# A change to a kernel

A Trainium2 kernel in raw Bass. Each change is traced through the code before it is run; then its result is given, and at the end why.

## The inputs

From the reference program:

~~~python
kernel_name = 'mk_xattn_seq_d4_seqx_r8_68c3e7'
~~~

The reference program's inputs, by name, type and shape:

~~~text
x: float32 [32, 64, 256]
ctx_2048: float32 [32, 64, 256]
mask_1x1xSxS2_fc1: float32 [1, 1, 64, 64]
mask_Bx1xSxS2_ff1: float32 [32, 1, 64, 64]
mask_BxS2_ik0: int32 [32, 64]
L0_xattn_ln1_s: float32 [256]
L0_xattn_ln1_b: float32 [256]
L0_xattn_w_qkv: float32 [256, 768]
L0_xattn_b_qkv: float32 [768]
L0_xattn_w_ao: float32 [256, 256]
L0_xattn_b_ao: float32 [256]
L0_xattn_ln2_s: float32 [256]
L0_xattn_ln2_b: float32 [256]
L0_xattn_w_q: float32 [256, 256]
L0_xattn_b_q: float32 [256]
L0_xattn_w_kv: float32 [256, 512]
L0_xattn_b_kv: float32 [512]
L0_xattn_w_co: float32 [256, 256]
L0_xattn_b_co: float32 [256]
L0_xattn_ln3_s: float32 [256]
L0_xattn_ln3_b: float32 [256]
L0_xattn_w1: float32 [256, 1024]
L0_xattn_b1: float32 [1024]
L0_xattn_w2: float32 [1024, 256]
L0_xattn_b2: float32 [256]
L1_xattn_q_w: float32 [256, 256]
L1_xattn_q_b: float32 [256]
L1_xattn_kv_w: float32 [256, 512]
L1_xattn_kv_b: float32 [512]
L1_xattn_out_w: float32 [256, 256]
L1_xattn_out_b: float32 [256]
L1_xattn_postnorm_w: float32 [256]
L1_xattn_mlp_w1: float32 [256, 1024]
L1_xattn_mlp_b1: float32 [1024]
L1_xattn_mlp_w2: float32 [1024, 256]
L1_xattn_mlp_b2: float32 [256]
L2_xattn_ln1_scale: float32 [256]
L2_xattn_ln1_offset: float32 [256]
L2_xattn_wq1: float32 [256, 2048]
L2_xattn_bq1: float32 [2048]
L2_xattn_wk1: float32 [256, 2048]
L2_xattn_bk1: float32 [2048]
L2_xattn_wv1: float32 [256, 2048]
L2_xattn_bv1: float32 [2048]
L2_xattn_wo1: float32 [2048, 256]
L2_xattn_bo1: float32 [256]
L2_xattn_bias_k1: float32 [1, 1, 16, 128]
L2_xattn_bias_v1: float32 [1, 1, 16, 128]
L2_xattn_ln2_scale: float32 [256]
L2_xattn_ln2_offset: float32 [256]
L2_xattn_wq2: float32 [256, 2048]
L2_xattn_bq2: float32 [2048]
L2_xattn_wk2: float32 [256, 2048]
L2_xattn_bk2: float32 [2048]
L2_xattn_wv2: float32 [256, 2048]
L2_xattn_bv2: float32 [2048]
L2_xattn_wo2: float32 [2048, 256]
L2_xattn_bo2: float32 [256]
L2_xattn_bias_k2: float32 [1, 1, 16, 128]
L2_xattn_bias_v2: float32 [1, 1, 16, 128]
L2_xattn_ln_mlp_scale: float32 [256]
L2_xattn_ln_mlp_offset: float32 [256]
L2_xattn_w_fc1: float32 [256, 1024]
L2_xattn_b_fc1: float32 [1024]
L2_xattn_w_fc2: float32 [1024, 256]
L2_xattn_b_fc2: float32 [256]
L3_xattn_ln1_w: float32 [256]
L3_xattn_ln1_b: float32 [256]
L3_xattn_ln2_w: float32 [256]
L3_xattn_ln2_b: float32 [256]
L3_xattn_maa_x: float32 [256]
L3_xattn_maa_w1: float32 [256, 160]
L3_xattn_maa_w2: float32 [5, 32, 256]
L3_xattn_maa_stack: float32 [5, 256]
L3_xattn_time_decay: float32 [256]
L3_xattn_decay_w1: float32 [256, 64]
L3_xattn_decay_w2: float32 [64, 256]
L3_xattn_faaaa: float32 [32, 8]
L3_xattn_Wr: float32 [256, 256]
L3_xattn_Wk: float32 [256, 256]
L3_xattn_Wv: float32 [256, 256]
L3_xattn_Wg: float32 [256, 256]
L3_xattn_Wo: float32 [256, 256]
L3_xattn_gn_w: float32 [256]
L3_xattn_gn_b: float32 [256]
L3_xattn_ffn_maa_k: float32 [256]
L3_xattn_ffn_maa_r: float32 [256]
L3_xattn_ffn_Wk: float32 [256, 256]
L3_xattn_ffn_Wr: float32 [256, 256]
L3_xattn_ffn_Wv: float32 [256, 256]
~~~

## The kernel

This version passes the check below. Parts that the changes do not touch are left out, as marked.

~~~python
import numpy as np
from contextlib import ExitStack
import concourse.bass as bass
from concourse import mybir
F32 = mybir.dt.float32
I32 = mybir.dt.int32
ALU = mybir.AluOpType
ACT = mybir.ActivationFunctionType
AX = mybir.AxisListType
BATCH, SEQ, DIM = 32, 64, 256
P = 128
PER_TILE = P // SEQ
TILES = BATCH // PER_TILE
ROUNDS = TILES // 2
DC = DIM // P
HIDDEN = 4 * DIM
HC = HIDDEN // P
HEADS, HEAD = 16, 16
PAIRS = HEADS // 2
MASKED = 10000.0
MINUS_INF = -1.0e30
BANK = 512
# ... lines 23 to 39 stand in the diff
        def _(sp):
            for sem in semaphores:
                sp.sem_clear(sem)
LN_EPS = 1e-5
L0_WEIGHTS = {"l0_w_qkv": (DIM, 3 * DIM), "l0_w_ao": (DIM, DIM), "l0_w_q": (DIM, DIM), "l0_w_kv": (DIM, 2 * DIM),
              "l0_w_co": (DIM, DIM), "l0_w1": (DIM, HIDDEN), "l0_w2": (HIDDEN, DIM)}
COLS = {}
for _n in (1, 2, 3):
# ... lines 48 to 56 left out
ROWS = {"l0_b_ao": "L0_xattn_b_ao", "l0_b_co": "L0_xattn_b_co", "l0_b2": "L0_xattn_b2"}
# ... lines 58 to 104 left out
def decoder_layer(nc, x_in, ctx, self_mask, cross_mask, x_out, w, col, row, ident, parity):
    with ExitStack() as held:
# ... lines 107 to 112 left out
        x_tile = [sb(f"x_tile{s}", [P, DIM]) for s in range(2)]
# ... lines 114 to 136 left out
        res = [sb(f"res{s}", [P, DIM]) for s in range(2)]
# ... lines 138 to 143 left out
        x_loaded = [sem(f"x_loaded{s}") for s in range(2)]
# ... lines 145 to 176 left out
        res_b_ready = sem("res_b_ready")
        y_ready = sem("y_ready")
        hid_in_psum = sem("hid_in_psum")
        hid_ready = sem("hid_ready")
        wq = [w["l0_w_qkv"][:, :, 0:DIM], w["l0_w_q"][:, :, :]]
        wk = [w["l0_w_qkv"][:, :, DIM:2 * DIM], w["l0_w_kv"][:, :, 0:DIM]]
        wv = [w["l0_w_qkv"][:, :, 2 * DIM:3 * DIM], w["l0_w_kv"][:, :, DIM:2 * DIM]]
        wo = [w["l0_w_ao"], w["l0_w_co"]]
# ... lines 185 to 190 stand in the diff
            for b in range(PER_TILE):
                sp.dma_start(mask1[b * SEQ:(b + 1) * SEQ, :], self_mask).then_inc(mask1_loaded, 16)
            for s in range(2):
                sp.dma_start(x_tile[s][:], x_in[bass.ts(s, P), :]).then_inc(x_loaded[s], 16)
                sp.dma_start(c_tile[s][:], ctx[bass.ts(s, P), :]).then_inc(c_loaded[s], 16)
                sp.dma_start(mask2[s][:], cross_mask[bass.ts(s, P), :]).then_inc(mask2_loaded[s], 16)
                sp.sem_inc(stored[s], 16)
            def store(i, s):
# ... lines 199 to 201 left out
            with sp.Fori(0, ROUNDS - 1) as i:
                for s in range(2):
# ... lines 204 to 206 left out
                    sp.dma_start(x_tile[s][:], x_in[bass.ds(i * 2 * P + (s + 2) * P, P), :]).then_inc(x_loaded[s], 16)
# ... lines 208 to 216 left out
            for s in range(2):
                store(ROUNDS - 1, s)
            for s in range(2):
                sp.wait_ge(stored[s], 16 * (ROUNDS + 1))
        @block.gpsimd
        def _(pool):
            nc.gpsimd.memset(minus_half[:], -0.5).then_inc(set_up, 1)
            for s in range(2):
                nc.gpsimd.memset(vp[s][:], 0.0).then_inc(set_up, 1)
            pool.wait_ge(set_up, 3)
            for s in range(2):
                for e in range(2):
                    nc.gpsimd.memset(vp[s][e * SEQ:(e + 1) * SEQ, :, :, e, HEAD:HEAD + 1], 1.0).then_inc(set_up, 1)
            def inverse_deviation(i, n, s):
                pool.wait_ge(var_ready, count(i, 6, 2 * n + s))
                nc.gpsimd.tensor_tensor(rstd[s][:], var_eps[s][:], minus_half[:], ALU.pow).then_inc(rstd_ready, 1)
# ... lines 233 to 247 stand in the diff
                act.wait_ge(xT_ready, count(i, 6, 2 * n + s))
                for c in range(DC):
                    last = nc.scalar.activation(hT[s][:, c, :], ps_a[s][:, c * P:(c + 1) * P], ACT.Identity,
                                                bias=col(f"l0_ln{n + 1}_b", c), scale=col(f"l0_ln{n + 1}_s", c))
                last.then_inc(hT_ready, 1)
            def queries(i, a, s):
                act.wait_ge(qv_in_psum, count(i, 4, 2 * a + s))
                for c in range(DC):
                    last = nc.scalar.activation(qT[s][:, c, :], ps_b[s][:, c * P:(c + 1) * P], ACT.Identity,
                                                bias=col(f"l0_bq{a}", c), scale=1.0)
                last.then_inc(q_ready, 1)
            def values(i, a, s):
                for e in range(2):
                    half = slice(e * SEQ, (e + 1) * SEQ)
                    last = nc.scalar.activation(
                        vp[s][half, :, :, e, 0:HEAD],
                        ps_b[s][half, DIM:2 * DIM].rearrange("k (b h d) -> k b h d", b=PER_TILE, h=PAIRS), ACT.Copy)
                last.then_inc(v_ready, 1)
            def exponentials(i, a, s):
                act.wait_ge(shifted, count(i, 4, 2 * a + s))
                nc.scalar.activation(probs[s][:], probs[s][:], ACT.Exp).then_inc(p_ready, 1)
            def probs_transposed(i, a, s):
                act.wait_ge(pT_in_psum, count(i, 8, 4 * a + 2 * s))
                nc.scalar.activation(pT[s][:, 0:PAIRS // 2, :], ps_a[s][:].rearrange("k (h q) -> k h q", q=P),
                                     ACT.Copy).then_inc(pT_lo_ready, 1)
            def attended_transposed(i, a, s):
                act.wait_ge(aT_in_psum, count(i, 4, 2 * a + s))
                for c in range(DC):
                    last = nc.scalar.activation(aT[s][:, c, :], ps_b[s][:, c * P:(c + 1) * P], ACT.Identity,
                                                bias=col(f"l0_bv{a}", c), scale=1.0)
                last.then_inc(aT_ready, 1)
            def hidden(i, s):
                for half, bank in enumerate((ps_a[s], ps_b[s])):
                    act.wait_ge(hid_in_psum, count(i, 4, 2 * s + half))
                    for c in range(HC // 2):
                        h = half * (HC // 2) + c
                        last = nc.scalar.activation(hidT[s][:, h, :], bank[:, c * P:(c + 1) * P], ACT.Gelu_apprx_tanh,
# ... lines 285 to 307 stand in the diff
            def layer_norm(i, n, s, source):
                links.mark(nc.vector.bn_stats(stats[s][:], source[:]))
                links.wait(i)
                nc.vector.memset(pad[s][:], 0.0)
                links.mark(nc.vector.bn_aggr(mean_var[s][:], stats[s][:]))
                links.wait(i)
                nc.vector.tensor_scalar(var_eps[s][:], mean_var[s][:, 1:2], LN_EPS, None, ALU.add).then_inc(var_ready, 1)
                dve.wait_ge(rstd_ready, count(i, 6, 2 * n + s))
                nc.vector.tensor_scalar(xn[s][:], source[:], mean_var[s][:, 0:1], rstd[s][:], ALU.subtract, ALU.mult
                                        ).then_inc(xn_ready, 1)
            def context_transposed(i, s):
                dve.wait_ge(cT_in_psum, count(i, 2, s))
                nc.vector.tensor_copy(cT[s][:], ps_b[s][:, 0:DIM].rearrange("f (c t) -> f c t", c=DC)
                                      ).then_inc(cT_ready, 1)
            def keys(i, a, s):
                dve.wait_ge(k_in_psum, count(i, 4, 2 * a + s))
                for c in range(DC):
                    for e in range(2):
                        last = nc.vector.tensor_scalar(kT[s][:, c, e, :], ps_a[s][:, c * P:(c + 1) * P],
                                                       col(f"l0_bk{a}", c), parity[:, e:e + 1], ALU.add, ALU.mult)
                last.then_inc(k_ready, 1)
            def mask_scores(i, a, s):
                mask, bias = (mask1, bias1) if a == 0 else (mask2[s], bias2[s])
                if a == 1:
                    dve.wait_ge(mask2_loaded[s], count(i, 1, 0) * 16)
                    links.mark(nc.vector.tensor_scalar(bias[:], mask[:], 1.0, MASKED, ALU.subtract, ALU.mult))
# ... lines 334 to 340 left out
            def shift_scores(i, a, s):
                bias = bias1 if a == 0 else bias2[s]
# ... lines 343 to 345 left out
                links.mark(nc.vector.tensor_tensor(flat, flat, bias[:].unsqueeze(1).to_broadcast([P, HEADS, SEQ]), ALU.add))
# ... lines 347 to 351 left out
            def probs_transposed(i, a, s):
                dve.wait_ge(pT_in_psum, count(i, 8, 4 * a + 2 * s + 1))
                nc.vector.tensor_copy(pT[s][:, PAIRS // 2:, :], ps_b[s][:].rearrange("k (h q) -> k h q", q=P)
                                      ).then_inc(pT_hi_ready, 1)
            def normalise(i, a, s):
                dve.wait_ge(o_in_psum, count(i, 4, 2 * a + s))
                o = ps_a[s][:, 0:HEADS * (HEAD + 1)].rearrange("q (h d) -> q h d", d=HEAD + 1)
                links.mark(nc.vector.reciprocal(inv_sum[s][:].unsqueeze(2), o[:, :, HEAD:HEAD + 1]))
                links.wait(i)
                nc.vector.tensor_tensor(att[s][:].rearrange("q (h d) -> q h d", d=HEAD), o[:, :, 0:HEAD],
                                        inv_sum[s][:].unsqueeze(2).to_broadcast([P, HEADS, HEAD]), ALU.mult
                                        ).then_inc(att_ready, 1)
            def add_residual(i, n, s):
                dve.wait_ge(y_in_psum, count(i, 6, 2 * n + s))
                dve.wait_ge(res_b_ready, count(i, 6, 2 * n + s))
                y = ps_a[s][:, 0:DIM]
                if n < 2:
                    nc.vector.tensor_tensor(res[s][:], y, res_b[s][:], ALU.add).then_inc(res_ready, 1)
                    dve.wait_ge(res_ready, count(i, 4, 2 * n + s))
                else:
                    dve.wait_ge(stored[s], (i + 1) * 16)
                    nc.vector.tensor_tensor(y_out[s][:], y, res_b[s][:], ALU.add).then_inc(y_ready, 1)
            for b in range(1):
# ... lines 375 to 407 stand in the diff
                pe.wait_ge(xn_ready, count(i, 6, 2 * n + s))
                for c in range(DC):
                    last = nc.tensor.transpose(ps_a[s][:, c * P:(c + 1) * P], xn[s][:, c * P:(c + 1) * P], ident)
                last.then_inc(xT_ready, 1)
            def context(i, s):
                pe.wait_ge(c_loaded[s], count(i, 1, 0) * 16)
                for c in range(DC):
                    last = nc.tensor.transpose(ps_b[s][:, c * P:(c + 1) * P], c_tile[s][:, c * P:(c + 1) * P], ident)
                last.then_inc(cT_in_psum, 1)
            def project(i, a, s):
# ... lines 418 to 438 left out
            def scores(i, a, s):
# ... lines 440 to 462 left out
            def attend(i, a, s):
# ... lines 464 to 479 left out
            def project_out(i, a, s):
# ... lines 481 to 485 left out
            def mlp_up(i, s):
# ... lines 487 to 493 left out
                    last.then_inc(hid_in_psum, 1)
            def mlp_down(i, s):
                for half in range(2):
                    pe.wait_ge(hid_ready, count(i, 4, 2 * s + half))
                    for c in range(HC // 2):
                        h = half * (HC // 2) + c
                        last = nc.tensor.matmul(ps_a[s][:, 0:DIM], hidT[s][:, h, :], w2[:, h, :],
# ... lines 501 to 521 stand in the diff
    with ExitStack() as held:
        semaphores, running = [], ExitStack()
        def sb(name, shape, dtype=F32):
            return held.enter_context(nc.sbuf_tensor("l1_" + name, shape, dtype))
        def sem(name):
            semaphores.append(held.enter_context(nc.semaphore("l1_" + name)))
            return semaphores[-1]
        x_tile = [sb(f"x_tile{s}", [P, DIM]) for s in range(2)]
        c_tile = [sb(f"c_tile{s}", [P, DIM]) for s in range(2)]
        mask = [sb(f"mask{s}", [P, SEQ], I32) for s in range(2)]
        bias = [sb(f"bias{s}", [P, 2 * SEQ]) for s in range(2)]
# ... lines 533 to 551 left out
        res = [sb(f"res{s}", [P, DIM]) for s in range(2)]
# ... lines 553 to 559 left out
        x_loaded = [sem(f"x_loaded{s}") for s in range(2)]
# ... lines 561 to 605 left out
        def _(sp):
# ... lines 607 to 611 left out
            for s in range(2):
                sp.dma_start(x_tile[s][:], x_in[bass.ts(s, P), :]).then_inc(x_loaded[s], 16)
# ... lines 614 to 620 left out
            with sp.Fori(0, ROUNDS - 1) as i:
                for s in range(2):
# ... lines 623 to 625 left out
                    sp.dma_start(x_tile[s][:], x_in[bass.ds(i * 2 * P + (s + 2) * P, P), :]).then_inc(x_loaded[s], 16)
# ... lines 627 to 635 left out
            for s in range(2):
                store(ROUNDS - 1, s)
            for s in range(2):
                sp.wait_ge(stored[s], 16 * (ROUNDS + 1))
        @block.gpsimd
        def _(pool):
            nc.gpsimd.memset(minus_half[:], -0.5).then_inc(set_up, 1)
            for s in range(2):
                nc.gpsimd.memset(v[s][:, :, :, HEAD:HEAD + 1], 1.0).then_inc(set_up, 1)
                nc.gpsimd.memset(bias[s][:, SEQ:], 0.0).then_inc(set_up, 1)
            pool.wait_ge(set_up, 5)
            with pool.Fori(0, ROUNDS) as i:
                for s in range(2):
                    pool.wait_ge(bias_ready, count(i, 2, s))
                    pool.wait_ge(x_loaded[s], count(i, 1, 0) * 16)
                    nc.gpsimd.tensor_tensor(res_b[s][:], x_tile[s][:], row["l1_out_b"], ALU.add).then_inc(res_b_ready, 1)
                    nc.gpsimd.tensor_tensor(final_b[s][:], x_tile[s][:], row["l1_mlp_b2"], ALU.add).then_inc(final_b_ready, 1)
# ... lines 653 to 656 left out
        def _(act):
# ... lines 658 to 661 left out
            def normed_transposed(i, s):
                act.wait_ge(xT_ready, count(i, 2, s))
                for c in range(DC):
                    last = nc.scalar.activation(hT[s][:, c, :], ps_a[s][:, c * P:(c + 1) * P], ACT.Identity,
                                                bias=0.0, scale=col("l1_postnorm_w", c))
                last.then_inc(hT_ready, 1)
            def queries(i, s):
                act.wait_ge(q_in_psum, count(i, 2, s))
                for c in range(DC):
                    last = nc.scalar.activation(qT[s][:, c, :], ps_b[s][:, c * P:(c + 1) * P], ACT.Identity,
                                                bias=col("l1_bq", c), scale=1.0)
                last.then_inc(q_ready, 1)
            def values(i, s):
                act.wait_ge(v_in_psum, count(i, 2, s))
                nc.scalar.activation(v[s][:, :, :, 0:HEAD].rearrange("k b h d -> k (b h) d"),
                                     ps_s[:, 2 + s, :].rearrange("k (m d) -> k m d", d=HEAD), ACT.Copy).then_inc(v_ready, 1)
            def exponentials(i, s):
                act.wait_ge(shifted, count(i, 2, s))
                nc.scalar.activation(probs[s][:], probs[s][:], ACT.Exp).then_inc(p_ready, 1)
            def probs_transposed(i, s):
                for half in range(2):
                    act.wait_ge(pT_in_psum, count(i, 8, 4 * s + 2 * half))
                    nc.scalar.activation(pT[s][:, 8 * half:8 * half + 4, :], ps_a[s][:].rearrange("k (h q) -> k h q", q=P),
                                         ACT.Copy).then_inc(pT_lo_ready, 1)
            def attended_transposed(i, s):
                act.wait_ge(aT_in_psum, count(i, 2, s))
                for c in range(DC):
                    last = nc.scalar.activation(aT[s][:, c, :], ps_b[s][:, c * P:(c + 1) * P], ACT.Identity,
                                                bias=col("l1_bv", c), scale=1.0)
                last.then_inc(aT_ready, 1)
            def hidden(i, s):
                for half, bank in enumerate((ps_a[s], ps_b[s])):
                    act.wait_ge(hid_in_psum, count(i, 4, 2 * s + half))
                    for c in range(HC // 2):
                        h = half * (HC // 2) + c
                        last = nc.scalar.activation(hidT[s][:, h, :], bank[:, c * P:(c + 1) * P], ACT.Gelu_apprx_tanh,
                                                    bias=col("l1_b1", h), scale=1.0)
                    last.then_inc(hid_ready, 1)
            act.wait_ge(set_up, 5)
            with act.Fori(0, ROUNDS) as i:
                for s in range(2):
                    latents_transposed(i, s)
                for s in range(2):
                    queries(i, s)
                    values(i, s)
                for s in range(2):
                    exponentials(i, s)
                for s in range(2):
                    probs_transposed(i, s)
                for s in range(2):
                    attended_transposed(i, s)
                for s in range(2):
                    normed_transposed(i, s)
                for s in range(2):
                    hidden(i, s)
        @block.vector
        def _(dve):
            links = Links(vector_step, dve, VECTOR_LINKS)
            def rms_norm(i, s):
                links.mark(nc.vector.bn_stats(stats[s][:], res[s][:]))
# ... lines 722 to 731 left out
                nc.vector.tensor_scalar(xn[s][:], res[s][:], rstd[s][:], None, ALU.mult).then_inc(xn_ready, 1)
            def context_transposed(i, s):
                dve.wait_ge(cT_in_psum, count(i, 2, s))
                nc.vector.tensor_copy(srcT[s][:, :, :, 0, :].rearrange("f c b t -> f (c b) t"),
                                      ps_b[s][:, 0:DIM].rearrange("f (m t) -> f m t", t=SEQ)).then_inc(cT_ready, 1)
            def keys(i, s):
                dve.wait_ge(k_in_psum, count(i, 2, s))
                for c in range(DC):
                    for e in range(2):
                        last = nc.vector.tensor_scalar(kT[s][:, c, e, :], ps_a[s][:, c * 2 * P:(c + 1) * 2 * P],
                                                       col("l1_bk", c), parity[:, e:e + 1], ALU.add, ALU.mult)
                last.then_inc(k_ready, 1)
            def mask_bias(i, s):
                dve.wait_ge(mask_loaded[s], count(i, 1, 0) * 16 * PER_TILE)
                nc.vector.tensor_scalar(bias[s][:, 0:SEQ], mask[s][:], 0.0, MINUS_INF, ALU.is_equal, ALU.mult).then_inc(bias_ready, 1)
            def mask_scores(i, s):
                dve.wait_ge(bias_ready, count(i, 2, s))
                dve.wait_ge(s_in_psum, count(i, 2, s))
                for g in range(4):
                    last = nc.vector.scalar_tensor_tensor(
                        out=probs[s][:, g, :, :], in0=ps_s[:, g, :].rearrange("q (h k) -> q h k", k=2 * SEQ),
                        scalar=scale, in1=bias[s][:].unsqueeze(1).to_broadcast([P, 2 * DC, 2 * SEQ]),
                        op0=ALU.mult, op1=ALU.add)
                last.then_inc(s_masked, 1)
            def shift_scores(i, s):
                dve.wait_ge(s_masked, count(i, 2, s))
                flat = probs[s][:].rearrange("q g h k -> q (g h) k")
                links.mark(nc.vector.tensor_reduce(row_max[s][:], flat, AX.X, ALU.max))
                links.wait(i)
                nc.vector.tensor_tensor(flat, flat, row_max[s][:].unsqueeze(2).to_broadcast([P, HEADS, 2 * SEQ]),
                                        ALU.subtract).then_inc(shifted, 1)
            def probs_transposed(i, s):
                for half in range(2):
                    dve.wait_ge(pT_in_psum, count(i, 8, 4 * s + 2 * half + 1))
                    nc.vector.tensor_copy(pT[s][:, 8 * half + 4:8 * half + 8, :], ps_b[s][:].rearrange("k (h q) -> k h q", q=P)
                                          ).then_inc(pT_hi_ready, 1)
            def normalise(i, s):
# ... lines 769 to 775 left out
            def add_residual(i, n, s):
                dve.wait_ge(y_in_psum, count(i, 4, 2 * n + s))
                y = ps_a[s][:, 0:DIM]
                if n == 0:
                    dve.wait_ge(res_b_ready, count(i, 2, s))
                    nc.vector.tensor_tensor(res[s][:], y, res_b[s][:], ALU.add).then_inc(res_ready, 1)
# ... lines 782 to 787 left out
            with dve.Fori(0, ROUNDS) as i:
                for s in range(2):
                    mask_bias(i, s)
                for s in range(2):
                    context_transposed(i, s)
                for s in range(2):
                    keys(i, s)
                for s in range(2):
                    mask_scores(i, s)
                    shift_scores(i, s)
                for s in range(2):
                    probs_transposed(i, s)
                for s in range(2):
                    normalise(i, s)
                for s in range(2):
                    add_residual(i, 0, s)
                for s in range(2):
                    rms_norm(i, s)
                for s in range(2):
                    add_residual(i, 1, s)
            links.check()
        @block.tensor
        def _(pe):
            def latents(i, s):
                pe.wait_ge(bias_ready, count(i, 2, s))
                pe.wait_ge(x_loaded[s], count(i, 1, 0) * 16)
                for c in range(DC):
                    last = nc.tensor.transpose(ps_a[s][:, c * P:(c + 1) * P], x_tile[s][:, c * P:(c + 1) * P], ident)
                last.then_inc(lT_in_psum, 1)
            def normed(i, s):
                pe.wait_ge(xn_ready, count(i, 2, s))
                for c in range(DC):
                    last = nc.tensor.transpose(ps_a[s][:, c * P:(c + 1) * P], xn[s][:, c * P:(c + 1) * P], ident)
                last.then_inc(xT_ready, 1)
            def context(i, s):
                pe.wait_ge(c_loaded[s], count(i, 1, 0) * 16)
                for c in range(DC):
                    last = nc.tensor.transpose(ps_b[s][:, c * P:(c + 1) * P], c_tile[s][:, c * P:(c + 1) * P], ident)
                last.then_inc(cT_in_psum, 1)
            def project(i, s):
# ... lines 828 to 846 left out
            def scores(i, s):
# ... lines 848 to 871 left out
            def attend(i, s):
# ... lines 873 to 888 left out
            def project_out(i, s):
# ... lines 890 to 894 left out
            def mlp_up(i, s):
# ... lines 896 to 903 left out
            def mlp_down(i, s):
# ... lines 905 to 912 left out
            with pe.Fori(0, ROUNDS) as i:
                for s in range(2):
                    latents(i, s)
                    context(i, s)
                for stage in (project, scores, transpose_probs, attend, transpose_attended, project_out, normed):
                    for s in range(2):
                        stage(i, s)
                for s in range(2):
                    mlp_up(i, s)
                for s in range(2):
                    mlp_down(i, s)
        running.close()
        cleared(nc, semaphores)
class Normed:
    def __init__(self, nc, sb, sem, x_tile, ps_x, scale_of, bias_of, ident):
        self.nc, self.x_tile, self.ps_x, self.scale_of, self.bias_of, self.ident = nc, x_tile, ps_x, scale_of, bias_of, ident
# ... lines 929 to 936 left out
        self.x_loaded = sem("x_loaded")
        self.norm_step = sem("norm_step")
# ... lines 939 to 943 left out
    def variances(self, dve, r):
        nc = self.nc
        dve.wait_ge(self.x_loaded, count(r, 1, 0) * 16)
        for u in range(2):
            nc.vector.bn_stats(self.stats[u][:], self.x_tile[:, u, :]).then_inc(self.norm_step, 1)
        for u in range(2):
            dve.wait_ge(self.norm_step, count(r, 4, u))
            nc.vector.memset(self.pad[u][:], 0.0)
            nc.vector.bn_aggr(self.mean_var[u][:], self.stats[u][:]).then_inc(self.norm_step, 1)
        for u in range(2):
            dve.wait_ge(self.norm_step, count(r, 4, 2 + u))
# ... lines 955 to 961 left out
    def normalised(self, dve, r):
        for u in range(2):
            dve.wait_ge(self.rstd_ready, count(r, 2, u))
            self.nc.vector.tensor_scalar(self.xn[:, u, :], self.x_tile[:, u, :], self.mean_var[u][:, 0:1], self.rstd[u][:],
# ... lines 966 to 973 left out
    def scaled(self, act, r):
        act.wait_ge(self.xT_in_psum, count(r, 1, 0))
        for c in range(DC):
            last = self.nc.scalar.activation(self.hT[:, c, :], self.ps_x[:, c * 2 * P:(c + 1) * 2 * P], ACT.Identity,
                                             bias=self.bias_of(c), scale=self.scale_of(c))
        last.then_inc(self.hT_ready, 1)
def wide_attention(nc, a, x_in, ctx, x_out, w, weights_loaded, col, row, ident, prefetch=None):
    with ExitStack() as held:
# ... lines 982 to 994 left out
        x_tile = sb("x_tile", [P, 2, DIM])
# ... lines 996 to 1017 left out
        norm = Normed(nc, sb, sem, x_tile, ps_x, lambda c: col(f"l2_ln{a}_s", c), lambda c: col(f"l2_ln{a}_b", c), ident)
        hT = norm.hT
        x_loaded, c_loaded, stored = norm.x_loaded, sem("c_loaded"), sem("stored")
# ... lines 1021 to 1051 left out
        def rounds(engine, body):
            with engine.Fori(0, ROUNDS - 1) as i:
                body(i, True)
            body(ROUNDS - 1, False)
        block = running.enter_context(nc.Block())
        @block.sync
        def _(sp):
            sp.dma_start(c_tile[:], rows_of(ctx, 0)).then_inc(c_loaded, 16)
            sp.dma_start(x_tile[:], rows_of(x_in, 0)).then_inc(x_loaded, 16)
# ... lines 1061 to 1063 left out
            with sp.Fori(0, ROUNDS - 1) as i:
# ... lines 1065 to 1070 left out
                sp.dma_start(x_tile[:], rows_of(x_in, i * ROUND + ROUND)).then_inc(x_loaded, 16)
# ... lines 1072 to 1074 left out
            sp.wait_ge(y_ready, 2 * ROUNDS)
            sp.dma_start(rows_of(x_out, (ROUNDS - 1) * ROUND), y_out[:]).then_inc(stored, 16)
            sp.wait_ge(stored, 16 * (ROUNDS + 1))
        @block.gpsimd
        def _(pool):
# ... lines 1080 to 1103 left out
            def body(i, more):
                pool.wait_ge(sums_read, count(i, 1, 0))
                for u in range(2):
                    nc.gpsimd.tensor_tensor(res_b[:, u, :], x_tile[:, u, :], row[f"l2_bo{a + 1}"], ALU.add).then_inc(res_b_ready, 1)
# ... lines 1108 to 1116 left out
        def _(act):
            def queries(i, h):
                act.wait_ge(q_in_psum, per_head(i, h))
                nc.scalar.activation(qT[:], ps_q[:, 0:ROUND], ACT.Identity, bias=col(f"l2_bq{a + 1}", h), scale=1.0
                                     ).then_inc(q_ready, 1)
            def values(i, g, u):
                act.wait_ge(v_in_psum, value_event(i, g, u))
                nc.scalar.activation(v[g % 2][u][:], ps_v[:], ACT.Copy).then_inc(v_ready, 1)
            def exponentials(i, h):
                for u in range(2):
                    act.wait_ge(shift_ready, per_head_tile(i, h, u))
                    nc.scalar.activation(probs[u][:], probs[u][:], ACT.Exp, bias=shift[u][:], scale=scale,
                                         accum_out=row_sum[u][:]).then_inc(exp_ready, 1)
# ... lines 1130 to 1136 left out
            def body(i, more):
                for h in range(HEADS + 1):
                    if h > 0:
                        exponentials(i, h - 1)
                    if h < HEADS:
                        queries(i, h)
                        g, r = divmod(h, 4)
                        if r % 2 and g < 3:
                            values(i, g + 1, r // 2)
# ... lines 1146 to 1150 left out
                if more:
                    for u in range(2):
                        values(i + 1, 0, u)
            norm.scaled(act, 0)
            for u in range(2):
                values(0, 0, u)
            rounds(act, body)
        @block.vector
        def _(dve):
            links = Links(vector_step, dve, L2_VECTOR_LINKS)
            def context(r):
                dve.wait_ge(cT_in_psum, count(r, 1, 0))
                nc.vector.tensor_copy(cT[:].rearrange("f c t -> f (c t)"), ps_v[:]).then_inc(cT_ready, 1)
            def keys(i, h):
                dve.wait_ge(k_in_psum, per_head(i, h))
                nc.vector.tensor_scalar(kT[:, :, 0:P], ps_k[:, 0:ROUND].rearrange("d (u k) -> d u k", u=2),
                                        col(f"l2_bk{a + 1}", h), None, ALU.add).then_inc(k_ready, 1)
# ... lines 1168 to 1180 left out
            def normalise(i, h):
                for u in range(2):
                    dve.wait_ge(exp_ready, per_head_tile(i, h, u))
                    links.mark(nc.vector.reciprocal(inv_sum[u][:], row_sum[u][:]))
                    links.wait(i)
                    nc.vector.tensor_scalar(probs[u][:], probs[u][:], inv_sum[u][:], None, ALU.mult).then_inc(p_ready, 1)
            def probs_transposed(i, h):
                dve.wait_ge(pT_in_psum, per_head(i, h))
                nc.vector.tensor_copy(pT[:].rearrange("k u q -> k (u q)"), ps_p[:, 0:ROUND]).then_inc(pT_ready, 1)
            def add_residual(i):
# ... lines 1191 to 1198 left out
            def body(i, more):
                links.begin()
                for h in range(HEADS + 1):
                    if h > 0:
                        maxima(i, h - 1)
                    if h == HEADS and more:
                        context(i + 1)
                    if h > 0:
                        normalise(i, h - 1)
                    if h < HEADS:
                        keys(i, h)
                    if h > 0:
                        probs_transposed(i, h - 1)
# ... lines 1212 to 1216 left out
                add_residual(i)
            norm.variances(dve, 0)
            norm.normalised(dve, 0)
            context(0)
# ... lines 1221 to 1230 left out
            links.check()
        @block.tensor
        def _(pe):
            def context(r):
                pe.wait_ge(c_loaded, count(r, 1, 0) * 16)
                for c in range(DC):
                    for u in range(2):
                        last = nc.tensor.transpose(ps_v[:, c * ROUND + u * P:c * ROUND + (u + 1) * P],
                                                   c_tile[:, u, c * P:(c + 1) * P], ident)
                last.then_inc(cT_in_psum, 1)
            def project(ps, weights, h, moving, ready):
# ... lines 1242 to 1245 left out
            def values(i, g, u):
# ... lines 1247 to 1255 left out
            def scores(i, h):
# ... lines 1257 to 1268 left out
            def attend(i, h):
# ... lines 1270 to 1277 left out
            def project_out(i, h):
# ... lines 1279 to 1295 left out
            def body(i, more):
                pe.wait_ge(norm.hT_ready, count(i, 1, 0))
                for h in range(HEADS):
                    project(ps_q, wq, h, hT, q_in_psum)
                    project(ps_k, wk, h, cT, k_in_psum)
                    if h >= 2:
                        project_out(i, h - 2)
# ... lines 1303 to 1305 left out
                    if r % 2 and g < 3:
                        values(i, g + 1, r // 2)
                    scores(i, h)
                    if h >= 1:
                        attend(i, h - 1)
                if more:
                    context(i + 1)
                    norm.transposed(pe, i + 1)
                project_out(i, HEADS - 2)
                transpose_probs(i, HEADS - 1)
                if more:
                    values(i + 1, 0, 0)
                attend(i, HEADS - 1)
                learned_value(i)
                if more:
                    values(i + 1, 0, 1)
                project_out(i, HEADS - 1)
                add_learned_value(i)
            context(0)
            norm.transposed(pe, 0)
            for u in range(2):
                values(0, 0, u)
# ... lines 1328 to 1335 left out
def wide_mlp(nc, x_in, x_out, w, col, row, ident, prefetch=None):
    with ExitStack() as held:
# ... lines 1338 to 1344 left out
        x_tile = sb("x_tile", [P, 2, DIM])
# ... lines 1346 to 1350 left out
        norm = Normed(nc, sb, sem, x_tile, ps_x, lambda c: col("l2_ln2_s", c), lambda c: col("l2_ln2_b", c), ident)
        x_loaded, stored = norm.x_loaded, sem("stored")
# ... lines 1353 to 1360 left out
        def rounds(engine, body):
            with engine.Fori(0, ROUNDS - 1) as i:
                body(i, True)
            body(ROUNDS - 1, False)
        block = running.enter_context(nc.Block())
        @block.sync
        def _(sp):
            sp.dma_start(x_tile[:], rows_of(x_in, 0)).then_inc(x_loaded, 16)
# ... lines 1369 to 1371 left out
            with sp.Fori(0, ROUNDS - 1) as i:
# ... lines 1373 to 1375 left out
                sp.dma_start(x_tile[:], rows_of(x_in, i * ROUND + ROUND)).then_inc(x_loaded, 16)
# ... lines 1377 to 1379 left out
            sp.wait_ge(y_ready, 2 * ROUNDS)
            sp.dma_start(rows_of(x_out, (ROUNDS - 1) * ROUND), y_out[:]).then_inc(stored, 16)
            sp.wait_ge(stored, 16 * (ROUNDS + 1))
        @block.gpsimd
        def _(pool):
# ... lines 1385 to 1387 left out
            def body(i, more):
                pool.wait_ge(sums_read, count(i, 1, 0))
                for u in range(2):
                    nc.gpsimd.tensor_tensor(res_b[:, u, :], x_tile[:, u, :], row["l2_b_fc2"], ALU.add).then_inc(res_b_ready, 1)
# ... lines 1392 to 1395 left out
        def _(act):
            def body(i, more):
                for j in range(4):
                    act.wait_ge(hid_in_psum, count(i, 4, j))
                    for c in range(2):
                        last = nc.scalar.activation(hidT[:, 2 * j + c, :], ps_hid[j][:, c * ROUND:(c + 1) * ROUND], ACT.Gelu,
                                                    bias=col("l2_b_fc1", 2 * j + c), scale=1.0)
# ... lines 1403 to 1408 left out
        def _(dve):
            def add_residual(i):
# ... lines 1411 to 1418 left out
            def body(i, more):
# ... lines 1420 to 1423 left out
                add_residual(i)
# ... lines 1425 to 1454 left out
def recurrent_layer(nc, x_in, ctx, x_out, w, col, ident, select, head_of):
    with ExitStack() as held:
# ... lines 1457 to 1465 left out
        x_tile = sb("x_tile", [P, 2, DIM])
# ... lines 1467 to 1494 left out
        res = sb("res", [P, 2, DIM])
# ... lines 1496 to 1502 left out
        x_loaded, rows_loaded, state_loaded, stored = (sem(n) for n in ("x_loaded", "rows_loaded", "state_loaded", "stored"))
# ... lines 1504 to 1547 left out
        def _(sp):
            def load_x(b0):
                sp.dma_start(x_tile[:], rows_of(x_in, b0 * SEQ)).then_inc(x_loaded, 16)
# ... lines 1551 to 1563 left out
            with sp.Fori(0, ROUNDS - 1) as i:
# ... lines 1565 to 1576 left out
            sp.wait_ge(y_ready, ROUNDS)
            sp.dma_start(rows_of(x_out, (ROUNDS - 1) * ROUND), y_out[:]).then_inc(stored, 16)
            sp.wait_ge(stored, 16 * (ROUNDS + 1))
        @block.gpsimd
        def _(pool):
# ... lines 1582 to 1585 left out
            def inverse_deviation(i, n, u):
                pool.wait_ge(var_ready, count(i, 4, 2 * n + u))
                nc.gpsimd.tensor_tensor(rstd[u][:], var_eps[u][:], minus_half[:], ALU.pow).then_inc(rstd_ready, 1)
            with pool.Fori(0, ROUNDS) as i:
                for u in range(2):
                    inverse_deviation(i, 0, u)
# ... lines 1592 to 1602 left out
                for u in range(2):
                    inverse_deviation(i, 1, u)
# ... lines 1605 to 1607 left out
        def _(act):
            links = Links(scalar_step, act, L3_SCALAR_LINKS)
            def normed_transposed(i, n, ps):
                act.wait_ge(xT_in_psum, count(i, 2, n))
                for c in range(DC):
                    last = nc.scalar.activation(xnT[n][:, c, :, 1:], ps[:, c * ROUND:(c + 1) * ROUND].rearrange(
                        "f (b t) -> f b t", t=SEQ), ACT.Identity, bias=col(f"l3_ln{n + 1}_b", c), scale=col(f"l3_ln{n + 1}_w", c))
                last.then_inc(xnT_ready, 1)
# ... lines 1616 to 1618 left out
            with act.Fori(0, ROUNDS) as i:
# ... lines 1620 to 1624 left out
                normed_transposed(i, 0, ps_m[0])
# ... lines 1626 to 1634 left out
                for c in range(DC):
                    last = nc.scalar.activation(rate[:, c, :], ps_j[1][:, c * ROUND:(c + 1) * ROUND], ACT.Exp,
                                                bias=col("l3_time_decay", c), scale=1.0)
# ... lines 1638 to 1648 left out
                for c in range(DC):
                    last = nc.scalar.activation(kk[:, c, :], ps_m[0][:, c * ROUND:(c + 1) * ROUND], ACT.Identity,
                                                bias=col("l3_gn_b", c), scale=col("l3_gn_w", c))
                last.then_inc(attT_ready, 1)
                normed_transposed(i, 1, ps_m[2])
# ... lines 1654 to 1657 left out
            links.check()
        @block.vector
        def _(dve):
            links = Links(vector_step, dve, L3_VECTOR_LINKS)
            def layer_norm(i, n, u, source):
# ... lines 1663 to 1685 left out
            with dve.Fori(0, ROUNDS) as i:
                dve.wait_ge(x_loaded, one(i) * 16)
                for u in range(2):
                    layer_norm(i, 0, u, x_tile)
# ... lines 1690 to 1710 left out
                for c in range(DC):
                    for q in range(HEAD8 // 2):
# ... lines 1713 to 1720 left out
                        for d in range(2):
                            run = s[c][:, 2 * q + d].rearrange("p b t -> p (b t)")
                            last = nc.vector.tensor_tensor_scan(run, wT[:, c].rearrange("p b t -> p (b t)"), run, 0.0,
# ... lines 1724 to 1726 left out
                    run = s[c][:].rearrange("p d b t -> p d (b t)")
                    nc.vector.tensor_tensor(run, run, rT[:, c, :].unsqueeze(1).to_broadcast([P, HEAD8, ROUND]), ALU.mult
# ... lines 1729 to 1763 left out
                links.mark(nc.vector.tensor_tensor(res[:].rearrange("p u d -> p (u d)"), ps_m[1][:],
                                                   x_tile[:].rearrange("p u d -> p (u d)"), ALU.add))
                links.wait(i)
                for u in range(2):
                    layer_norm(i, 1, u, res)
# ... lines 1769 to 1778 left out
                nc.vector.scalar_tensor_tensor(out=y_out[:], in0=part_y[:], scalar=0.5, in1=res[:], op0=ALU.mult, op1=ALU.add
                                               ).then_inc(y_ready, 1)
            links.check()
        @block.tensor
        def _(pe):
# ... lines 1784 to 1799 left out
            with pe.Fori(0, ROUNDS) as i:
# ... lines 1801 to 1940 left out
def laid_out(inputs):
# ... lines 1942 to 1961 left out
    out["cols"] = np.concatenate([a[name].reshape(-1)[first:first + n].reshape(-1, P).T for name, first, n in COLS.values()], 1)
    out["rows"] = np.concatenate([a[name].reshape(-1) for name in ROWS.values()])[None]
# ... lines 1964 to 1976 left out
~~~

## The check

Each version is built for the chip and then run in the instruction-level simulator with its race detector on. The run must end, and the outputs must be finite and agree with the reference within bounds. A version can fail by a data race, a semaphore race, a deadlock, NaN or inf, wrong values, a read of memory that it has not written, or a refusal by the build. The simulator fills memory that was never written with NaN and refuses most reads of bytes that still belong to an earlier tile. The race detector takes semaphore waits and drains, with what follows from them, as order. Queue order serves between TensorE's matmuls and transposes, except in the row-tile case below; on another engine it does not order a compute instruction's write after an earlier compute instruction's read, whatever the distance. It also counts as data races, when nothing orders them, two engines on one PSUM bank and 32-partition quadrant, reads included; two matmuls from different row tiles of one tiling mode into one bank and quadrant; and two Pool instructions in which different Q7 cores both read or both write the same 16 partitions, the cores being counted from each operand's start partition. A wait on an engine's compute instruction covers its earlier compute instructions. Most reads of SBUF or PSUM bytes last written under another tensor's name are refused, padding included.

## Change 1, to the kernel above

~~~diff
--- before.py
+++ after.py
@@ -23,17 +23,40 @@
 class Links:
     def __init__(self, sem, engine, per_round):
         self.sem, self.engine, self.per_round, self.n = sem, engine, per_round, 0
-    def begin(self):
-        self.n = 0
+    def begin(self, n=0):
+        self.n = n
     def mark(self, instruction):
         self.n += 1
         return instruction.then_inc(self.sem, 1)
     def wait(self, i):
         self.engine.wait_ge(self.sem, i * self.per_round + self.n)
-    def check(self):
-        assert self.n == self.per_round, f"links per round: {self.n}, stated {self.per_round}"
+    def check(self, ahead=0):
+        n = self.n - ahead
+        assert n == self.per_round, f"links per round: {n}, stated {self.per_round}"
 def count(i, per_round, k):
     return i * per_round + k + 1
+def skewed(engine, lag, *stages, links=None):
+    n = len(stages)
+    def run(k, i, s):
+        for step in stages[k]:
+            step(i, s)
+    for k in range(lag):
+        run(k, 0, 0)
+    ahead = links.n if links else 0
+    with engine.Fori(0, ROUNDS - 1) as i:
+        for k in range(n):
+            if k + lag < n:
+                run(k + lag, i, 0)
+            else:
+                run(k + lag - n, i + 1, 0)
+            run(k, i, 1)
+    if links:
+        links.check(ahead)
+        links.begin(ahead)
+    for k in range(n):
+        if k + lag < n:
+            run(k + lag, ROUNDS - 1, 0)
+        run(k, ROUNDS - 1, 1)
 def cleared(nc, semaphores):
     with nc.Block() as block:
         @block.sync
@@ -185,6 +208,7 @@
         w1, w2 = w["l0_w1"], w["l0_w2"]
         scale = HEAD ** -0.5
         VECTOR_LINKS = 26
+        LAG = 3
         block = running.enter_context(nc.Block())
         @block.sync
         def _(sp):
@@ -233,15 +257,13 @@
             def residual_with_bias(n, s, source, bias):
                 nc.gpsimd.tensor_tensor(res_b[s][:], source[:], row[bias], ALU.add).then_inc(res_b_ready, 1)
             pool.wait_ge(set_up, 7)
-            with pool.Fori(0, ROUNDS) as i:
-                for s in range(2):
-                    inverse_deviation(i, 0, s)
-                for s in range(2):
-                    residual_with_bias(0, s, x_tile[s], "l0_b_ao")
-                for n, bias in ((1, "l0_b_co"), (2, "l0_b2")):
-                    for s in range(2):
-                        inverse_deviation(i, n, s)
-                        residual_with_bias(n, s, res[s], bias)
+            def norm_step(n):
+                return lambda i, s: inverse_deviation(i, n, s)
+            def residual(n):
+                return lambda i, s: residual_with_bias(n, s, x_tile[s] if n == 0 else res[s], ("l0_b_ao", "l0_b_co", "l0_b2")[n])
+            skewed(pool, LAG,
+                   (norm_step(0),), (residual(0),), (), (), (), (), (), (norm_step(1), residual(1)),
+                   (), (), (), (), (), (), (norm_step(2), residual(2)), (), (), ())
         @block.scalar
         def _(act):
             def normed_transposed(i, n, s):
@@ -285,23 +307,12 @@
                                                     bias=col("l0_b1", h), scale=1.0)
                     last.then_inc(hid_ready, 1)
             act.wait_ge(set_up, 7)
-            with act.Fori(0, ROUNDS) as i:
-                for a in range(2):
-                    for s in range(2):
-                        normed_transposed(i, a, s)
-                    for s in range(2):
-                        queries(i, a, s)
-                        values(i, a, s)
-                    for s in range(2):
-                        exponentials(i, a, s)
-                    for s in range(2):
-                        probs_transposed(i, a, s)
-                    for s in range(2):
-                        attended_transposed(i, a, s)
-                for s in range(2):
-                    normed_transposed(i, 2, s)
-                for s in range(2):
-                    hidden(i, s)
+            def attention(a):
+                of = lambda step: lambda i, s: step(i, a, s)
+                return (tuple(map(of, steps)) for steps in (
+                    (normed_transposed,), (queries, values), (exponentials,), (probs_transposed,), (), (attended_transposed,), ()))
+            skewed(act, LAG,
+                   (), *attention(0), *attention(1), (lambda i, s: normed_transposed(i, 2, s),), (hidden,), ())
         @block.vector
         def _(dve):
             links = Links(vector_step, dve, VECTOR_LINKS)
@@ -375,33 +386,19 @@
                 dve.wait_ge(mask1_loaded, 16 * PER_TILE)
                 nc.vector.tensor_scalar(bias1[:], mask1[:], 1.0, MASKED, ALU.subtract, ALU.mult).then_inc(vector_set_up, 1)
                 dve.wait_ge(vector_set_up, 1)
-            with dve.Fori(0, ROUNDS) as i:
-                for a in range(2):
-                    for s in range(2):
-                        if a == 0:
-                            dve.wait_ge(x_loaded[s], count(i, 1, 0) * 16)
-                            layer_norm(i, 0, s, x_tile[s])
-                        else:
-                            layer_norm(i, 1, s, res[s])
-                    if a == 0:
-                        for s in range(2):
-                            context_transposed(i, s)
-                    for s in range(2):
-                        keys(i, a, s)
-                    for s in range(2):
-                        mask_scores(i, a, s)
-                        shift_scores(i, a, s)
-                    for s in range(2):
-                        probs_transposed(i, a, s)
-                    for s in range(2):
-                        normalise(i, a, s)
-                    for s in range(2):
-                        add_residual(i, a, s)
-                for s in range(2):
-                    layer_norm(i, 2, s, res[s])
-                for s in range(2):
-                    add_residual(i, 2, s)
-            links.check()
+            def first_norm(i, s):
+                dve.wait_ge(x_loaded[s], count(i, 1, 0) * 16)
+                layer_norm(i, 0, s, x_tile[s])
+            def attention(a):
+                def residual_and_norm(i, a, s):
+                    add_residual(i, a, s)
+                    layer_norm(i, a + 1, s, res[s])
+                of = lambda step: lambda i, s: step(i, a, s)
+                return (tuple(map(of, steps)) for steps in (
+                    (keys,), (mask_scores, shift_scores), (probs_transposed,), (normalise,), (), (residual_and_norm,)))
+            skewed(dve, LAG,
+                   (first_norm,), (context_transposed,), *attention(0), (), *attention(1),
+                   (), (), (lambda i, s: add_residual(i, 2, s),), links=links)
         @block.tensor
         def _(pe):
             def normed(i, n, s):
@@ -501,21 +498,13 @@
                                                 start=(h == 0), stop=(h == HC - 1))
                 last.then_inc(y_in_psum, 1)
             pe.wait_ge(set_up, 7)
-            with pe.Fori(0, ROUNDS) as i:
-                for a in range(2):
-                    for s in range(2):
-                        normed(i, a, s)
-                        if a == 0:
-                            context(i, s)
-                    for stage in (project, scores, transpose_probs, attend, transpose_attended, project_out):
-                        for s in range(2):
-                            stage(i, a, s)
-                for s in range(2):
-                    normed(i, 2, s)
-                for s in range(2):
-                    mlp_up(i, s)
-                for s in range(2):
-                    mlp_down(i, s)
+            def attention(a):
+                of = lambda step: lambda i, s: step(i, a, s)
+                return (tuple(map(of, steps)) for steps in (
+                    (project,), (scores,), (transpose_probs,), (attend,), (transpose_attended,), (project_out,)))
+            skewed(pe, LAG,
+                   (), (lambda i, s: normed(i, 0, s), context), *attention(0), (lambda i, s: normed(i, 1, s),), *attention(1),
+                   (lambda i, s: normed(i, 2, s),), (mlp_up,), (mlp_down,))
         running.close()
         cleared(nc, semaphores)
 def resampler_layer(nc, x_in, ctx, key_mask, x_out, w, col, row, ident, parity):
~~~

### Trace

1. The hunks, in order.
 - `Links.begin(n=0)`, `check(ahead=0)`: the Python counter behind `vector_step` waits.
 - `skewed(engine, lag, *stages, links=None)`: new emitter. It runs slot 0 `lag` stages ahead of slot 1 and wraps slot 0 into round `i + 1`.
 - `LAG = 3` in layer 0.
 - Pool: the `Fori` becomes `skewed` over `rstd`, `res_b`; semaphores `rstd_ready`, `res_b_ready`.
 - ScalarE: `hT`, `qT`, `vp`, `probs`, `pT`, `aT`, `hidT`; banks `ps_a[s]`, `ps_b[s]`.
 - VectorE: the same with `links=links`; `VECTOR_LINKS` stays 26.
 - TensorE: the same; scores and projections in `ps_a`, `ps_b` and whatever bank scores use.

2. Stage counts. Pool: (norm0), (res0), five empty, (norm1,res1) as index 7 if the empties are counted: `(norm_step(0),), (residual(0),), (), (), (), (), (), (norm_step(1), ...)`. Indices 0, 1, 2-6, 7; then six empties 8-13, norm2 at 14, then three empties 15-17. Total 18.
 ScalarE: index 0 empty, attention(0) seven entries 1-7, attention(1) 8-14, normed2 at 15, hidden 16, empty 17. Total 18.
 VectorE: 0 first_norm, 1 context, attention(0) six entries 2-7, empty 8, attention(1) 9-14, empties 15, 16, add_residual 17. Total 18.
 TensorE: 0 empty, 1 normed0+context, 2-7 attention(0), 8 normed1, 9-14 attention(1), 15 normed2, 16 up, 17 down. Total 18. All agree, so every engine uses the same skew.

3. ScalarE placement: attention(0) is normed 1, (queries, values) 2, exp 3, probs 4, empty 5, attended 6, empty 7. TensorE: project 2, scores 3, transpose_probs 4, attend 5, transpose_attended 6, project_out 7. VectorE: keys 2, mask 3, probs 4, normalise 5, empty 6, residual 7. Within one stage the chain is PE to ACT/DVE; exponentials of stage 3 feed PE stage 4. The generators returned by `attention` are unpacked with `*`, and `a` is bound by closure per call, so no late binding arises. Inside `residual_and_norm(i, a, s)` the parameter shadows `a`, and `of` passes it.

4. Emission order. Prologue: stages 0, 1, 2 of s0, round 0. Loop for k=0..17: slot 0 at k+3 (round i) while k<15, else slot 0 at k-15 (round i+1); then slot 1 at k. Slot 0 order over time: 0-2, then 3-17, then 0-2 of the next round: each stage of each round once, ascending. Final round: k=0..14 gives slot 0 stages 3-17, slot 1 all 18. Every stage runs ROUNDS = 8 times per slot (TILES 16, ROUNDS 8), with the loop doing 7.

5. The counts are the issue: can a shared semaphore's increments come in another order than the stated indices? `xn_ready` uses `count(i, 6, 2 * n + s)`, with events n0s0, n0s1, n1s0, n1s1, n2s0, n2s1 as 1..6. With skew, slot 0 norms are emitted at: VectorE stage 0, 7 and 14 for n=0, 1, 2. Times on slot 0 (position k = stage-3): -3, 4, 11, next round 15. Slot 1: 0, 7, 14. Order: s0n0 (-3), s1n0 (0), s0n1 (4), s1n1 (7), s0n2 (11), s1n2 (14), next s0n0 (15). Strict alternation, so the indices hold for one norm per seven stages.

6. General rule: an event at stage p for slot 0 falls at p-3, slot 1 at p. For one attention-step semaphore, stages p and p+7: p-3, p, p+4, p+7, next p+15. Alternates: period 4 counts hold (`qv_in_psum`, `shifted`, `aT_in_psum`, `k_in_psum`, `o_in_psum`). `pT_in_psum` has period 8 with two increments per stage, lo then hi, `4a+2s`, and holds likewise. `y_in_psum`: PE stages 7, 14, 17: 4, 7, 11, 14, then slot 0 at 14, slot 1 at 17, next round 22. At k=14 slot 0 runs stage 17 first, `run(k + lag...)` precedes `run(k, i, 1)`, so slot 0's y n=2 (fifth in index, count 5) is emitted before slot 1's stage 14 project_out a=1 (count 4). The event order is s0n0, s1n0, s0n1, s0n2, s1n1, s1n2. The indices are `2n+s` : s1n1 is 3, s0n2 is 4. These are swapped.

7. Test the swap on VectorE. `add_residual` waits `dve.wait_ge(y_in_psum, count(i, 6, 2 * n + s))`. At k=14 VectorE first runs slot 0 stage 17, n=2, s=0: waits i*6+5. Then slot 1 stage 14, `residual_and_norm(1, s=1)`: waits i*6+4. On TensorE, at k=14: mlp_down(i,0) makes the value i*6+4, then project_out(i,1,1) makes i*6+5. VectorE's wait for 5 thus needs project_out(i,1,1), which sits behind mlp_down on the TensorE queue. Does project_out(i,1,1) depend on VectorE's slot 0 stage 17? It needs `aT_ready` of stage 13 for slot 1, from ScalarE k=13, fed by VectorE normalise stage 12: earlier. Its bank is `ps_a[1]`, read by VectorE normalise earlier and hidden from slot 0 not at all. So project_out can proceed, the value reaches 5, and VectorE goes on with both results present. The over-wait is satisfied and the other wait (4) is already covered. No deadlock and no early read: at the time of the s1n1 wait VectorE has already seen 5.

8. Is `res_b_ready` skewed the same? Pool: residual stages 1, 7, 14. Slot positions: -2, 1, 4, 7, 11, 14, next 16. Alternates. VectorE at k=14 waits s0n2: i*6+5. Pool at k=11 runs norm2 and res2 for slot 0: fifth event. s1n1 is Pool stage 7 at k=7: fourth. Correct order.

9. `rstd_ready`, `var_ready`: Pool norms at stages 0, 7, 14, as on VectorE. Correct. `xT_ready` on PE at stages 1, 8, 15: -2, 1, 5, 8, 12, 15, next 16: correct; ScalarE `hT_ready` also 1, 8, 15.

10. `hid_in_psum`, `count(i, 4, 2 * s + half)`: stage 16 slot 0 at k=13, slot 1 at k=16, next 31. Alternates. `hid_ready` the same. `cT_in_psum`, `cT_ready` period 2, stage 1: -2, 1, next 16. Correct. `y_ready`: s0 at k=14, s1 at 17.

11. `res_ready`, `count(i, 4, 2 * n + s)`, n<2: stages 7, 14 give 4, 7, 11, 14. Correct. VectorE's own wait reads it at once. `stored` is per slot.

12. sync engine: is the load order fit for the skew? SP runs `for s in range(2)` per round: loads for slot 0 with i+1, then slot 1. Lines 199-201, 204-206 are left out; the wait in 199-201 uses `y_ready`, presumably slot 0 first. Slot 0 of round i+1 needs x_tile[0], loaded after slot 0's round i events, k=14 at the latest, and is used at k=15. Does any wait in SP for slot 0 depend on slot 1's late events? If left-out lines wait on `count(i, 2, s)` of `y_ready`, slot 0 is count 1, at k=14, ahead of k=15. Slot 1 store follows at k=17. Whether x_tile reload covers its last readers (Pool residual stage 1) rests on the waits in lines 204-206, on `res_b_ready` and `xn_ready` for n=0. That closes for `x_tile`.

13. PSUM sharing. `ps_a[s]`, `ps_b[s]` are per slot, so slots do not collide there. Scores: lines 440-462 left out. Layer 1 has `ps_s[:, 2 + s, :]` and a four-bank `ps_s` shared by the slots. With 8 banks, layer 0's two pairs take 4, and scores [128, 16, 64] fp32 take 4096 bytes, so either `ps_s` is per slot or shared. If shared, scores stage 3 of slot 1 at k=3 follows slot 0 at k=0; VectorE mask_scores of slot 0 also at k=0, and PE must wait on it through lines left out.

14. Waits with counts on PE guard bank reuse: does the y swap touch another consumer? At k=14 PE mlp_down(i,0) writes `ps_a[0]`; readers of `y_in_psum` are VectorE only. The next writer of `ps_a[0]` is project(i+1,0,0) at k=17 (stage 2), or normed at stage 1, k=16: `xn_ready` for s0 next round comes from VectorE k=15, after its add_residual at k=14. `ps_b[0]`: context at stage 1, k=16, writes `ps_b[0]`, last read by ScalarE hidden half 1 of slot 0, observed by PE through `hid_ready` in mlp_down at k=14. Closed.

15. Semaphore race: `y_in_psum` has one incrementer, PE, in queue order, so its waits are met by one order of increments. With value 5 awaited for s0n2, the increments come from PE only. VectorE's wait for i*6+4 then has no added meaning. Both reads are ordered after both writes. No second engine increments.

16. Links. Marks per stage on VectorE: layer_norm 2 per call, per slot 6, twelve in all; normalise 1 x4 = 4; shift marks per call, two; mask a=1 one per slot. 12+4+8+2 = 26. Prologue runs stages 0-2 for slot 0: `ahead` = 2 (keys and context mark nothing). In the loop, marks reach 2+26 with i*26+n: at k=15 stage 0 of round i+1 uses `i + 1` in `links.wait(i)`, with n already counting past it: n = 2+24+... . The wait value becomes (i+1)*26 + n.

17. Work that out. After the prologue n=2, vector_step=2. In loop trip 0, s0 stage 0 of round 1 at k=15 is the last marking stage except none at k=16, 17 (slot 1 stages 15-17 mark nothing). Before it, marks total 2 + 24 = 26 emitted (26 less the two of s0 norm 0). Its first mark makes n=27, real value 27. `links.wait(i + 1)` from `layer_norm(i + 1, ...)` asks (0+1)*26 + 27 = 53. The actual value is 27, and nothing but VectorE's later marks raises `vector_step`.

18. Can something printed rescale this? `run(k + lag - n, i + 1, 0)` passes `i + 1` to `first_norm(i, s)`, then `layer_norm(i, 0, s, x_tile[s])`, then `links.wait(i)` = `i * self.per_round + self.n`. `begin` is called only after the loop and `self.n` keeps growing inside it. `check(ahead)` passes: 28-2 = 26. VectorE therefore waits for 53 with 27 in hand, just after its own `bn_stats`, and is stopped for ever. Other engines then stop at `var_ready` and SP at `stored`.

19. Forecast: the `y_in_psum` swap at k=14 is harmless, being over-waited. The link wait in the wrapped first norm is certain on every schedule at the end of trip 0: VectorE waits on its own later increments. The run should hang.

Verdict before the run: it deadlocks (chance of passing: 4 in 100).

### Result

The version deadlocked.

~~~text
DeadlockException: Deadlock detected!
simulate(): machine quiescent with 23 timeline(s) still parked — deadlock:
  core 0 I-1329: parked on SemWait { wait: SyncWait { sync_type: semaphore, id: 115, ant_name: Some("l0_xn_ready"), wait_mode: sem_ge_reg, wait_value: None, wait_reg: Some("PE_tmp_1326") }, receive_overhead_ns: 29 }
  core 0 I-235: parked on SemWait { wait: SyncWait { sync_type: semaphore, id: 113, ant_name: Some("l0_var_ready"), wait_mode: sem_ge_reg, wait_value: None, wait_reg: Some("Pool_tmp_232") }, receive_overhead_ns: 35 }
  core 0 I-377: parked on SemWait { wait: SyncWait { sync_type: semaphore, id: 116, ant_name: Some("l0_xT_ready"), wait_mode: sem_ge_reg, wait_value: None, wait_reg: Some("Activation_tmp_374") }, receive_overhead_ns: 8 }
[cut]
~~~

## Trying a fix

Steps 17 and 18 found it: `links.wait(i + 1)` asks 53 of `vector_step` at 27, so `l0_var_ready` (`Pool_tmp_232`), then `l0_xT_ready` and `l0_xn_ready`, stay short. The wrapped call in `skewed` must drop one `per_round` from `links.n`, since its round number already adds it.

~~~diff
--- before.py
+++ after.py
@@ -49,5 +49,9 @@
                 run(k + lag, i, 0)
             else:
+                if links:
+                    links.n -= links.per_round
                 run(k + lag - n, i + 1, 0)
+                if links:
+                    links.n += links.per_round
             run(k, i, 1)
     if links:
~~~

At k = 15 `links.n` is 26 and becomes 0, so the first wrapped wait asks (i + 1) * 26 + 1, which is 27 in trip 0, and the second asks 28. Restoring 26 leaves `check` at 28 - 2. The final round still starts from 2. The `y_in_psum` swap stays covered by the wait for the larger count. The remaining risk is a left-out load or bank guard that relied on the old slot order, above all the order of the SP loads and stores. Chance of passing: 80 in 100.

The patched version passed the check.

The run confirms the count after the repair; it was not run on a chip. The patch cures the fault and gives up no overlap, since wrapped waits ask for marks already issued. "must drop one `per_round` from `links.n`" is too strong: taking the trip's number in `wait` would do as well. The forecast's 26 at k = 15 rests partly on left-out shift lines. No other printed place needs mending.

## Why change 1 failed

The rule comes from the code: the round given to `links.wait` and the running `links.n` have to start from the same trip. In the old loop the round always equalled the trip and the count began each round at zero, which protected the same formula. A chip would hang too: the Trainium skill's page on debugging hangs lists unsatisfiable semaphore waits as a cause (not run).

The trace in hindsight. Steps 16 to 18 decided it; 27 against 53 recounts correctly, as does 28-2 = 26. No printed message line shows VectorE on `vector_step`: that stop is read from the code, and the pass of a patch that changes only this count bears it out.

One statement does not fit the message. Step 18: "Other engines then stop at `var_ready`": of the printed lines only Pool's does; PE stops at `l0_xn_ready` and Activation at `l0_xT_ready`.

Step 18's "SP at `stored`" is wrong: SP's waits on `stored` come only after its loop, and in the loop `store` waits on `y_ready`; its line is not printed. Steps 7, 12 and 13 also lean on left-out lines, and step 16's two marks per shift call does too, though the total meets `VECTOR_LINKS = 26`.

The swapped `y_in_psum` order of step 6 is real and stands in the patched version unchanged; that pass supports calling it harmless under this checker.

To carry over. When a software-pipelined loop runs a stage for round `i + 1` inside trip `i`, recompute every wait built from a round number plus a running counter, comparing it with the increments made by that point on the first wrapped stage.
